# A change to a kernel

A Trainium2 kernel in raw Bass. Each change is traced through the code before it is run; then its result is given, and at the end why.

## The inputs

The reference program's inputs, by name, type and shape:

~~~text
x: float32 [64, 128, 256]
ctx_1024: float32 [64, 128, 256]
mask_BxS2_ik0: int32 [64, 128]
mask_BxS2_bk0: bool [64, 128]
L0_attn_in_proj_w: float32 [1312, 256]
L0_attn_conv_w: float32 [512, 1, 4]
L0_attn_conv_b: float32 [512]
L0_attn_A_log: float32 [32]
L0_attn_Dp: float32 [32]
L0_attn_dt_bias: float32 [32]
L0_attn_norm_w: float32 [512]
L0_attn_out_proj_w: float32 [256, 512]
L0_xattn_Wq: float32 [256, 256]
L0_xattn_bq: float32 [256]
L0_xattn_Wk: float32 [256, 256]
L0_xattn_bk: float32 [256]
L0_xattn_Wv: float32 [256, 256]
L0_xattn_bv: float32 [256]
L0_ffn_Wr: float32 [256, 16]
L0_ffn_Wg: float32 [16, 256, 128]
L0_ffn_Wu: float32 [16, 256, 128]
L0_ffn_Wd: float32 [16, 128, 256]
L0_ffn_Sg: float32 [256, 256]
L0_ffn_Su: float32 [256, 256]
L0_ffn_Sd: float32 [256, 256]
L1_attn_w_qkv: float32 [256, 768]
L1_attn_w_proj: float32 [256, 256]
L1_xattn_ln_x_w: float32 [256]
L1_xattn_ln_x_b: float32 [256]
L1_xattn_ln_l_w: float32 [256]
L1_xattn_ln_l_b: float32 [256]
L1_xattn_Wq: float32 [256, 512]
L1_xattn_Wkv: float32 [256, 1024]
L1_xattn_q_scale: float32 [64]
L1_xattn_k_scale: float32 [64]
L1_xattn_Wo: float32 [512, 256]
L1_xattn_ln_o_w: float32 [256]
L1_xattn_ln_o_b: float32 [256]
L1_ffn_weight: float32 [256, 256]
~~~

## The kernel

This version passes the check below. Parts that the changes do not touch are left out, as marked.

~~~python
from contextlib import ExitStack
import numpy as np
import concourse.bass as bass
from concourse import mybir
F32 = mybir.dt.float32
BF16 = mybir.dt.bfloat16
F16 = mybir.dt.float16
I32 = mybir.dt.int32
U32 = mybir.dt.uint32
U8 = mybir.dt.uint8
ACT = mybir.ActivationFunctionType
ALU = mybir.AluOpType
AX = mybir.AxisListType
NB, T, D = 64, 128, 256
P = 128
DC = D // P
DI, NH, HP, NS, NCONV = 512, 32, 16, 128, 4
IC = DI // P
AH, AW = 16, 16
NG = AH // 4
NE, FF, FS = 16, 128, 256
NBLK = NE + FS // FF
XH, XW = 8, 64
LN_EPS, RMS_EPS, L2_EPS, Q_EPS = 1e-5, 1e-5, 1e-12, 1e-8
MASK0 = 10000.0
NEG = -1e30
ROUND = 1.5 * 2.0 ** 23
CHAIN0, CHAIN1 = 38, 19
PCHAIN0, PCHAIN1 = 3, 9
def two_layers(nc, x_d, ctx_d, m0_d, m1_d, w_in, conv_w, conv_b, a_log, d_p, dt_bias, norm_w, w_out,
               wq0, bq0, wk0, bk0, wv0, bv0, w_r, w_g, w_u, w_d, s_g, s_u, s_d, w_qkv, w_proj,
               lnx_w, lnx_b, lnl_w, lnl_b, wq1, wkv1, q_sc, k_sc, wo1, lno_w, lno_b, w_tern, out_d):
    with ExitStack() as ctx:
        def sb(name, shape, dt=F32):
            return ctx.enter_context(nc.sbuf_tensor(name, shape, dt))
        PER = {}
        SEM = {}
        BASE = {"out_done": 16}
        def sig(name, per=1):
            SEM[name] = ctx.enter_context(nc.semaphore(name))
            PER[name] = per
        def share(names):
            sig(names[0], len(names))
            for k, n in enumerate(names):
                SEM[n], PER[n], BASE[n] = SEM[names[0]], len(names), k
        def at(name, b, k=1):
            return b * PER[name] + k + BASE.get(name, 0)
        Win = sb("Win", [P, DC, 2 * DI + 2 * NS + NH])
        Wout = sb("Wout", [P, IC, D])
        Wq0 = sb("Wq0", [P, DC, D])
# ... lines 51 to 65 left out
        Wql = sb("Wql", [P, DC, XH * XW])
        Wkvl = sb("Wkvl", [P, DC, 2 * XH * XW])
        Wol = sb("Wol", [P, IC, D])
        Wtq = sb("Wtq", [P, DC, D], BF16)
        wscale = sb("wscale", [P, 4])
        convw = sb("convw", [P, IC, NCONV])
        convb = sb("convb", [P, IC])
        normw = sb("normw", [P, IC])
        Aneg = sb("Aneg", [P, NH])
        Dpb = sb("Dpb", [P, NH])
        dtb = sb("dtb", [P, NH])
        qks = sb("qks", [P, 2])
        lnx = sb("lnx", [P, 2, DC])
        lnl = sb("lnl", [P, 2, DC])
        lno = sb("lno", [P, 2, D])
        ident = sb("ident", [P, P])
        identb = sb("identb", [P, P], BF16)
        triu = sb("triu", [P, P])
        strict = sb("strict", [P, P])
        causal = sb("causal", [P, 4, P], BF16)
        ones = sb("ones", [P, P])
        onesb = sb("onesb", [1, P], BF16)
        iota = sb("iota", [P, NE])
        half_pow = sb("half_pow", [P, XH])
        eps = sb("eps", [P, 2])
        x = sb("x", [P, D])
        ctx0 = sb("ctx0", [P, D])
        mask0i = sb("mask0i", [1, T], I32)
        mrow = sb("mrow", [P, NG, T], F16)
        big0 = sb("big0", [P, 6144])
        xn0 = sb("xn0", [P, D])
        xT0 = sb("xT0", [P, DC, T])
# ... lines 98 to 101 left out
        th0 = sb("th0", [P, DI])
        xs2 = sb("xs2", [P, IC, T])
        bcT = sb("bcT", [P, 2, T])
        cbm = sb("cbm", [P, T])
        dts = sb("dts", [P, 8, NH])
        xdt = sb("xdt", [P, DI])
        ss0 = sb("ss0", [P, 4])
# ... lines 109 to 143 left out
        A = [ctx.enter_context(nc.psum_tensor(f"A{i}", [P, 512], F32)) for i in range(4)]
        B = [ctx.enter_context(nc.psum_tensor(f"B{i}", [P, 512], F32)) for i in range(4)]
        def cut(t, at, c):
            return t[:, at:at + c * P].rearrange("p (c t) -> p c t", c=c)
        Wt = cut(big0, 0, 2 * DC).rearrange("p (c h) t -> p c (h t)", c=DC)
        y2 = xc[:, :, :].rearrange("p c t -> p (c t)")
        sq0 = xs2[:, :, :].rearrange("p c t -> p (c t)")
        xD, yT, ctxT, o0, x2 = th0, cut(xdt, 0, IC), cut(gz, 0, DC), xn0, x1
        QT0, KT0 = cut(big0, 4096, NG), cut(big0, 4608, DC)
        thf, hg, hh, hT = (big0[:, 512 * k:512 * k + 512] for k in range(4))
        QT1, KT1 = qlT, klT[:, 0, :].rearrange("p (c t) -> p c t", c=DC)
        sq1, qn = big1[:, 2048:2560], big1[:, 512:1024]
        kn = big1[:, 1024:2048].rearrange("p (c n) -> p c n", c=2)
        olT, o1, oT1, lT, fo, xf = cut(big1, 512, IC), xn1, xT1, xT1, l5, l5
        R = big0[:, 0:4096].rearrange("p (h t) -> p h t", t=T)
        Ed = [big0[:, 4096 + 512 * i:4608 + 512 * i].rearrange("p (h t) -> p h t", t=T) for i in range(2)]
        Mh = [big0[:, 5120 + 512 * i:5632 + 512 * i].rearrange("p (h t) -> p h t", t=T) for i in range(2)]
        Yt = big0[:, 0:1024]
        S0 = big0[:, 0:2048].rearrange("p (j g k) -> p j g k", j=4, g=NG)
        PT0 = big0[:, 2048:4096].rearrange("p (j g q) -> p j g q", j=4, g=NG)
        S1 = big1[:, 0:2048].rearrange("p (j g k) -> p j g k", j=4, g=NG)
        PT1 = big1[:, 2048:4096].rearrange("p (j g q) -> p j g q", j=4, g=NG)
        for n, per in (("x_in", 16), ("ctx0_in", 16), ("mask0_in", 16), ("ctx1_in", 16), ("mask1_in", 16), ("out_done", 16)):
            sig(n, per)
        for LNS in (("ln1", "ln2", "ln3"), ("ln4", "lnc", "ln5", "ln6", "lno", "ln7")):
            for what in ("var", "rstd", "xn"):
                share([f"{n}_{what}" for n in LNS])
            for what in ("Tps", "T"):
                share([f"{n}_{what}" for n in LNS if n not in ("ln5", "lno", "ln7")])
        for n, per in (("ip", 3), ("bcT", 1), ("xpad", 1), ("tz", 1), ("dt_abs", 1), ("dt_pre", 1),
                       ("dt_exp", 1), ("a", 1), ("R", 4), ("conv", 1), ("conv_th", 1), ("xs2", 1), ("CB", 1),
                       ("cbm", 1), ("xsT", 1), ("xdt", 1), ("arg", 8), ("E", 8), ("M", 8), ("Yk", 8), ("Yt", 2), ("Yb", 2), ("y2", 1), ("ss", 1),
                       ("rms", 1), ("yg", 1), ("yTps", 1), ("yT", 1), ("mamba", 1), ("x1", 1),
                       ("ctxTps", 1), ("ctxT", 1), ("mrow", 1), ("qk0", 3), ("q0c", 1), ("k0c", 1), ("v0c", 1), ("S0", 4), ("S0max", 4), ("P0", 4),
                       ("PT0ps", 4), ("PT0v", 2), ("PT0s", 2), ("PV0", 2), ("OT0", 1), ("x2", 1),
                       ("rout", 1), ("rmax", 1), ("rexp", 1), ("cw", 1), ("gu", 10), ("gth", 5), ("hh", 5),
                       ("hTps", 5), ("hT", 5), ("down", 1), ("x3", 1)):
            sig(n, per)
        for n, per in (("qk1", 3), ("q1c", 1), ("k1c", 1), ("v1c", 1), ("S1", 4), ("S1max", 4), ("P1", 4), ("PT1ps", 4), ("PT1v", 2), ("PT1s", 2), ("PV1", 2), ("OT1", 1),
                       ("o1", 1), ("oT1ps", 1), ("oT1", 1), ("proj1", 1), ("x4", 1), ("mrow1", 1),
# ... lines 184 to 193 left out
        for n in ("passed_SP", "passed_DVE", "passed_Pool"):
            sig(n)
        for n in ("w_in", "pads", "consts", "dve_setup", "act_setup", "pe_setup"):
            sig(n, 0)
        steps = {"dve0": 0, "dve1": 0, "pool0": 0, "pool1": 0}
        def link(eng, name, b, ins, bare=False):
            if name in steps:
                steps[name] += 1
            ins.then_inc(SEM[name], 1)
            eng.wait_ge(SEM[name], at(name, b, steps.get(name, 1)))
            if bare:
                eng.sem_inc(SEM[f"passed_{eng.engine.name}"], 1)
        def weave(gen0, gen1, order=None):
            gens = (gen0, gen1)
            come_to = [next(g, None) if g else None for g in gens]
            for layer, name in order or ORDER:
                while come_to[layer] == name:
                    come_to[layer] = next(gens[layer], None)
            assert come_to == [None, None], come_to
            for n in ("dve0", "dve1", "pool0", "pool1"):
                assert steps[n] in (0, PER[n]), (n, steps[n])
                steps[n] = 0
        def program(eng, first, layer0, layer1):
            weave(first(0), None, [(0, "ln1"), (0, "ln1a"), (0, "ln1n")])
            weave(layer0(0, 1), None)
            with eng.Fori(0, NB - 2) as i:
                weave(layer0(i + 1, i + 2), layer1(i))
            weave(layer0(NB - 1, None), layer1(NB - 2))
            weave(None, layer1(NB - 1))
        WOVEN = """
# ... lines 224 to 231 left out
        ORDER = [(k % 2, step) for k, run in enumerate(WOVEN.split("|")) for step in run.split()]
        Pl = big1[:, 0:2048].rearrange("p (k n) -> p k n", k=4)
        PTl = big1[:, 2048:4096].rearrange("p (k n) -> p k n", k=4)
        BANKS_DONE = (0, 2, 1, 3)
        def head_at(k, i):
            return 2 * (2 * (k % 2) + i) + k // 2
# ... lines 238 to 242 left out
            def load(dst, src, slow=False):
                nonlocal n_w
                sp.dma_start(dst, src, allow_slow_non_contiguous=slow).then_inc(SEM["w_in"], 16)
                n_w += 16
            def chunks(dst, src):
                load(dst[:, :, :], src.rearrange("(c p) n -> p c n", p=P))
# ... lines 249 to 288 left out
            def in0(b, first=False):
                if not first:
                    sp.wait_ge(SEM["x1"], at("x1", b, 0))
                sp.dma_start(x[:, :], x_d[bass.ds(b, 1)].rearrange("a p d -> (a p) d")).then_inc(SEM["x_in"], 16)
                if not first:
                    sp.wait_ge(SEM["ctxTps"], at("ctxTps", b, 0))
                sp.dma_start(ctx0[:, :], ctx_d[bass.ds(b, 1)].rearrange("a p d -> (a p) d")).then_inc(SEM["ctx0_in"], 16)
                if not first:
                    sp.wait_ge(SEM["mrow"], at("mrow", b, 0))
                sp.dma_start(mask0i[:, :], m0_d[bass.ds(b, 1), :]).then_inc(SEM["mask0_in"], 16)
            def in1(b, first=False):
                if not first:
                    sp.wait_ge(SEM["lnc_xn"], at("lnc_xn", b - 1))
                sp.dma_start(ctx1[:, :], ctx_d[bass.ds(b, 1)].rearrange("a p d -> (a p) d")).then_inc(SEM["ctx1_in"], 16)
                if not first:
                    sp.wait_ge(SEM["mrow1"], at("mrow1", b, 0))
                    sp.sem_inc(SEM["passed_SP"], 1)
                sp.dma_start(mask1i[:, :], m1_d[bass.ds(b, 1), :]).then_inc(SEM["mask1_in"], 16)
            def out1(b):
                sp.wait_ge(SEM["x6"], at("x6", b))
                sp.dma_start(out_d[bass.ds(b, 1)].rearrange("a p d -> (a p) d"), x6[:, :]).then_inc(SEM["out_done"], 16)
# ... lines 310 to 321 left out
        def _(pool):
# ... lines 323 to 329 left out
            g.memset(half_pow[:], -0.5)
            g.memset(eps[:, 0:1], LN_EPS)
            g.memset(eps[:, 1:2], 16.0 * RMS_EPS)
            g.memset(cw[:], 0.5)
            g.memset(onesb[:], 1.0)
            g.memset(causal[:], 0.0)
            g.memset(ident[:], 0.0)
            g.memset(identb[:], 0.0)
            g.memset(triu[:], 1.0)
            g.memset(strict[:], 1.0)
            g.memset(ones[:], 1.0).then_inc(SEM["pads"], 1)
            pool.wait_ge(SEM["pads"], 1)
            g.affine_select(out=ident[:, :], in_=ident[:, :], compare_op=ALU.not_equal, fill=1.0, base=0,
                            pattern=[[-1, P]], channel_multiplier=1)
            g.affine_select(out=identb[:, :], in_=identb[:, :], compare_op=ALU.not_equal, fill=1.0, base=0,
                            pattern=[[-1, P]], channel_multiplier=1)
            g.affine_select(out=triu[:, :], in_=triu[:, :], compare_op=ALU.is_ge, fill=0.0, base=0,
                            pattern=[[1, P]], channel_multiplier=-1)
            g.affine_select(out=strict[:, :], in_=strict[:, :], compare_op=ALU.is_gt, fill=0.0, base=0,
                            pattern=[[-1, P]], channel_multiplier=1)
            g.affine_select(out=causal[:, :, :], in_=causal[:, :, :], compare_op=ALU.is_ge, fill=NEG, base=0,
                            pattern=[[0, 4], [-1, P]], channel_multiplier=1)
            g.iota(iota[:, :], pattern=[[1, NE]], base=0, channel_multiplier=0,
                   allow_small_or_imprecise_dtypes=True).then_inc(SEM["consts"], 1)
            def rstd(n, mv, b, c):
                pool.wait_ge(SEM[f"{n}_var"], at(f"{n}_var", b))
                link(pool, c, b, g.tensor_tensor(mv[:, 2:3], mv[:, 1:2], eps[:, 0:1], ALU.add))
                g.tensor_tensor(mv[:, 3:4], mv[:, 2:3], half_pow[:, 0:1], ALU.pow).then_inc(SEM[f"{n}_rstd"], 1)
            def first(b):
                yield "ln1"
                rstd("ln1", mv0, b, "ln1_eps")
            def layer0(b, following):
                yield "cv1"
                pool.wait_ge(SEM["a"], at("a", b))
                for k in range(4):
                    h = slice(8 * k, 8 * k + 8)
                    g.tensor_tensor(R[:, h, :], triu[:, :].unsqueeze(1).broadcast_to([P, 8, T]),
                                    dts[:, 7, h].unsqueeze(2).broadcast_to([P, 8, T]), ALU.mult).then_inc(SEM["R"], 1)
                yield "y1"
                pool.wait_ge(SEM["ss"], at("ss", b))
                link(pool, "pool0", b, g.tensor_tensor(ss0[:, 1:2], ss0[:, 0:1], eps[:, 1:2], ALU.add))
                g.tensor_tensor(ss0[:, 2:3], ss0[:, 1:2], half_pow[:, 0:1], ALU.pow).then_inc(SEM["rms"], 1)
                yield "ln2"
                rstd("ln2", mv0, b, "pool0")
                yield "ln3"
                rstd("ln3", mv0, b, "pool0")
                if following is not None:
                    yield from first(following)
            def layer1(b):
# ... lines 379 to 382 left out
                def unit(k):
                    yield f"lq{k}"
                    pool.wait_ge(SEM["latss"], at("latss", b, k + 1))
                    link(pool, "pool1", b, g.tensor_tensor(l2[:, k, :], l2[:, k, :], half_pow[:, :], ALU.pow), bare=True)
                    g.tensor_scalar(l2[:, k, :], l2[:, k, :], 1.0 / L2_EPS, None, ALU.min).then_inc(SEM["latr"], 1)
                yield from unit(0)
                yield "ln5"
                rstd("ln5", mv1, b, "pool1")
                yield "ln6"
                rstd("ln6", mv1, b, "pool1")
                pool.wait_ge(SEM["ln5_xn"], at("ln5_xn", b))
                g.tensor_tensor(x4[:, :], x4[:, :], lno[:, 1, :], ALU.add).then_inc(SEM["x4b"], 1)
                yield from unit(1)
# ... lines 396 to 398 left out
                yield "ln7"
                rstd("ln7", mv1, b, "pool1")
            program(pool, first, layer0, layer1)
        @block.vector
        def _(dve):
            v = nc.vector
            dve.wait_ge(SEM["w_in"], loads[0])
            dve.wait_ge(SEM["consts"], 1)
            v.memset(x6[:], 0.0).then_inc(SEM["out_done"], 16)
            for c in range(IC):
                v.tensor_scalar(Wout[:, c, :], Wout[:, c, :], normw[:, c:c + 1], None, ALU.mult)
            dve.wait_ge(SEM["act_setup"], 1)
            v.tensor_scalar(Aneg[:, :], Aneg[:, :], -1.0, None, ALU.mult)
            for k in range(2):
                v.tensor_reduce(par[:, k:k + 1], ident[:, :].rearrange("p (a s w) -> p a s w", s=2, w=AW)[:, :, k, :], AX.XY, ALU.add)
            v.tensor_scalar(qks[:, 0:1], qks[:, 0:1], qks[:, 1:2], None, ALU.mult)
            v.tensor_reduce(wscale[:, 0:1], Wt[:, :, :], AX.XY, ALU.add, apply_absolute_value=True).then_inc(SEM["dve_setup"], 1)
            dve.wait_ge(SEM["pe_setup"], 1)
            dve.wait_ge(SEM["dve_setup"], 1)
            v.tensor_scalar(par[:, :], par[:, :], AW ** -0.5, None, ALU.mult)
            v.memset(mask_w[0:1, :], MASK0)
            v.tensor_scalar(wscale[:, 1:2], A[0][:, 0:1], 1.0 / (D * D), Q_EPS, ALU.mult, ALU.add).then_inc(SEM["dve_setup"], 1)
# ... lines 421 to 428 left out
            dve.wait_ge(SEM["dve_setup"], 5)
            v.tensor_scalar(Wtq[:, :, :], Wt[:, :, :], 1.0, -1.0, ALU.min, ALU.max)
            v.tensor_scalar(wscale[:, 3:4], wscale[:, 1:2], 1.0 / 127.0, None, ALU.mult).then_inc(SEM["dve_setup"], 1)
            dve.wait_ge(SEM["dve_setup"], 6)
            def norm(n, src, dst, st, mv, c, b, then):
                link(dve, c, b, v.bn_stats(st[:, :], src), bare=True)
                v.bn_aggr(mv[:, 0:2], st[:, :]).then_inc(SEM[f"{n}_var"], 1)
                yield then
                dve.wait_ge(SEM[f"{n}_rstd"], at(f"{n}_rstd", b))
                v.tensor_scalar(dst[:, :], src, mv[:, 0:1], mv[:, 3:4], ALU.subtract, ALU.mult).then_inc(SEM[f"{n}_xn"], 1)
            def scores(b, banks, S, mx, n):
                for j in range(4):
                    yield f"m{j}"
                    dve.wait_ge(SEM[f"S{n}"], at(f"S{n}", b, j + 1))
                    pj = banks[j][:, :].rearrange("p (g k) -> p g k", g=NG)
                    largest = v.tensor_reduce(mx[:, 4 * j:4 * j + 4], pj, AX.X, ALU.max, negate=True)
                    if j < 2:
                        link(dve, f"dve{n}", b, largest)
                        v.tensor_tensor(S[:, j, :, :], pj, mx[:, 4 * j:4 * j + 4].unsqueeze(2).broadcast_to([P, NG, T]),
                                        ALU.add).then_inc(SEM[f"S{n}max"], 1)
                    else:
                        largest.then_inc(SEM[f"S{n}max"], 1)
            def evac(b, banks, PT, n):
                for j in (0, 2):
                    yield f"t{j}"
                    dve.wait_ge(SEM[f"PT{n}ps"], at(f"PT{n}ps", b, j + 1))
                    v.tensor_copy(PT[:, j, :, :], banks[j][:, :].rearrange("p (g q) -> p g q", g=NG)).then_inc(SEM[f"PT{n}v"], 1)
            def headout(b, bank, rc, o, c):
                pv = bank[:, :].rearrange("p (h w) -> p h w", w=32)
                link(dve, c, b, v.reciprocal(rc[:, :].unsqueeze(2), pv[:, :, AW:AW + 1]))
                return v.tensor_tensor(o[:, :].rearrange("p (h w) -> p h w", w=AW), pv[:, :, 0:AW],
                                       rc[:, :].unsqueeze(2).broadcast_to([P, AH, AW]), ALU.mult)
            def first(b):
                yield "ln1"
                dve.wait_ge(SEM["x_in"], at("x_in", b, 16))
                yield from norm("ln1", x[:, :], xn0, st0, mv0, "ln1_st", b, "ln1a")
            def layer0(b, following):
                L = lambda ins, bare=False: link(dve, "dve0", b, ins, bare)
                yield "ip2"
                dve.wait_ge(SEM["ip"], at("ip", b, 2))
                v.tensor_tensor(dts[:, 0, :], A[3][:, 2 * T:2 * T + NH], dtb[:, :], ALU.add).then_inc(SEM["dt_pre"], 1)
                yield "ip3"
                dve.wait_ge(SEM["dt_exp"], at("dt_exp", b))
                u, s, s2, q = dts[:, 1, :], dts[:, 2, :], dts[:, 3, :], dts[:, 4, :]
                L(v.tensor_scalar(dts[:, 5, :], u, 2.0, None, ALU.add))
                L(v.reciprocal(dts[:, 5, :], dts[:, 5, :]))
                L(v.tensor_tensor(s, u, dts[:, 5, :], ALU.mult))
                L(v.tensor_tensor(s2, s, s, ALU.mult))
                L(v.tensor_scalar(q, s2, 1.0 / 15, None, ALU.mult))
                for k in (13, 11, 9, 7, 5, 3):
                    L(v.scalar_tensor_tensor(q, q, 1.0 / k, s2, ALU.add, ALU.mult))
                L(v.scalar_tensor_tensor(q, q, 1.0, s, ALU.add, ALU.mult))
                L(v.tensor_scalar(dts[:, 0, :], dts[:, 0, :], 0.0, None, ALU.max))
                L(v.scalar_tensor_tensor(dts[:, 6, :], q, 2.0, dts[:, 0, :], ALU.mult, ALU.add))
                v.tensor_tensor(dts[:, 7, :], dts[:, 6, :], Aneg[:, :], ALU.mult).then_inc(SEM["a"], 1)
                yield "cv1"
                dve.wait_ge(SEM["xpad"], at("xpad", b))
                for k in range(NCONV):
                    for c in range(IC):
                        src, wk = xpad[:, c, k:k + T], convw[:, c, k:k + 1]
                        if k == 0:
                            last = v.tensor_scalar(xc[:, c, :], src, wk, convb[:, c:c + 1], ALU.mult, ALU.add)
                        else:
                            last = v.scalar_tensor_tensor(xc[:, c, :], src, wk, xc[:, c, :], ALU.mult, ALU.add)
                    if k < NCONV - 1:
                        L(last)
                    else:
                        last.then_inc(SEM["conv"], 1)
                yield "cv2"
                dve.wait_ge(SEM["CB"], at("CB", b))
                v.tensor_tensor(cbm[:, :], A[0][:, 0:T], triu[:, :], ALU.mult).then_inc(SEM["cbm"], 1)
                dve.wait_ge(SEM["conv_th"], at("conv_th", b))
                v.scalar_tensor_tensor(xs2[:, :, :].rearrange("p c t -> p (c t)"), th0[:, :], 1.0,
                                       xc[:, :, :].rearrange("p c t -> p (c t)"), ALU.add, ALU.mult).then_inc(SEM["xs2"], 1)
                yield "cv3"
                dve.wait_ge(SEM["xsT"], at("xsT", b))
                heads = lambda t: t.rearrange("p (h w) -> p h w", w=HP)
                wide = lambda t: t.unsqueeze(2).broadcast_to([P, NH, HP])
                v.tensor_tensor(heads(xdt[:, :]), heads(A[1][:, :]), wide(dts[:, 6, :]), ALU.mult)
                v.tensor_tensor(heads(xD[:, :]), heads(A[1][:, :]), wide(Dpb[:, :]), ALU.mult).then_inc(SEM["xdt"], 1)
                for k in range(8):
                    yield f"ssd{k + 1}"
                    dve.wait_ge(SEM["E"], at("E", b, k + 1))
                    if k >= 2:
                        dve.wait_ge(SEM["Yk"], at("Yk", b, k - 1))
                    v.tensor_tensor(Mh[k % 2], Ed[k % 2], cbm[:, :].unsqueeze(1).broadcast_to([P, 4, T]),
                                    ALU.mult).then_inc(SEM["M"], 1)
                    if k == 0:
                        dve.wait_ge(SEM["tz"], at("tz", b))
                        v.scalar_tensor_tensor(gz[:, :], tz[:, :], 1.0, A[2][:, :], ALU.add, ALU.mult)
                yield "y1"
                for half in range(2):
                    dve.wait_ge(SEM["Yb"], at("Yb", b, half + 1))
                    o = slice(half * DI // 2, (half + 1) * DI // 2)
                    last = v.tensor_tensor(heads(y2[:, o]), A[1 + half][:, :].rearrange("p (h w) -> p h w", w=32)[:, :, 0:HP],
                                           heads(xD[:, o]), ALU.add)
# ... lines 525 to 527 left out
                dve.wait_ge(SEM["mask0_in"], at("mask0_in", b, 16))
                v.tensor_scalar(mrow[0:1, :, :], mask0i[:, :].unsqueeze(1).broadcast_to([1, NG, T]), 1.0, -1.0,
                                ALU.mult, ALU.add).then_inc(SEM["mrow"], 1)
                yield "y3h"
# ... lines 532 to 539 left out
                v.tensor_tensor(KT0[:, :, :], A[3][:, 0:D].rearrange("p (c k) -> p c k", c=DC),
                                bqk0[:, 1, :].unsqueeze(2).broadcast_to([P, DC, T]), ALU.add).then_inc(SEM["k0c"], 1)
                yield "qk3"
                dve.wait_ge(SEM["qk0"], at("qk0", b, 3))
# ... lines 544 to 555 left out
                dve.wait_ge(SEM["rout"], at("rout", b))
                v.tensor_reduce(rt[:, 0, 0:1], A[2][:, 0:NE], AX.X, ALU.max, negate=True).then_inc(SEM["rmax"], 1)
                yield "g0"
                dve.wait_ge(SEM["rexp"], at("rexp", b))
# ... lines 560 to 597 left out
            def layer1(b):
                L = lambda ins: link(dve, "dve1", b, ins)
# ... lines 600 to 619 left out
                def unit(k):
                    yield f"lq{k}"
                    dve.wait_ge(SEM["latsq"], at("latsq", b, k + 1))
                    v.tensor_reduce(l2[:, k, :], heads(sq1[:, :]), AX.X, ALU.add).then_inc(SEM["latss"], 1)
                    yield f"ln{k}u"
                    dve.wait_ge(SEM["latr"], at("latr", b, k + 1))
                    v.tensor_tensor(heads(dst[k]), heads((B[3], B[0], B[1])[k][:, :]), l2[:, k, :].unsqueeze(2).broadcast_to([P, XH, XW]),
                                    ALU.mult).then_inc(SEM["latn"], 1)
# ... lines 628 to 685 left out
        def _(act):
            s = nc.scalar
            act.wait_ge(SEM["w_in"], loads[0])
            s.activation(Aneg[:, :], Aneg[:, :], ACT.Exp).then_inc(SEM["act_setup"], 1)
            act.wait_ge(SEM["dve_setup"], 6)
            def copyT(n, bank, dst, b, wb=None):
                act.wait_ge(SEM[f"{n}_Tps"], at(f"{n}_Tps", b))
                pt = bank[:, 0:DC * T].rearrange("p (c t) -> p c t", c=DC)
                if wb is None:
                    s.activation(dst[:, :, :], pt, ACT.Copy).then_inc(SEM[f"{n}_T"], 1)
                else:
                    for c in range(DC):
                        last = s.activation(dst[:, c, :], pt[:, c, :], ACT.Identity, bias=wb[:, 1, c:c + 1], scale=wb[:, 0, c:c + 1])
                    last.then_inc(SEM[f"{n}_T"], 1)
            def attention(b, banks, QT, V, S, PT, mx, n):
# ... lines 701 to 710 left out
                else:
# ... lines 712 to 717 left out
                    act.wait_ge(SEM["qk1"], at("qk1", b, 3))
                    s.activation(V[:, :, 0:AW], banks[1][:, 0:D].rearrange("p (h w) -> p h w", w=AW), ACT.Copy).then_inc(SEM["v1c"], 1)
                for j in range(4):
                    yield f"m{j}"
# ... lines 722 to 729 left out
                for j in (1, 3):
                    yield f"t{j}"
                    act.wait_ge(SEM[f"PT{n}ps"], at(f"PT{n}ps", b, j + 1))
                    s.activation(PT[:, j, :, :], banks[j][:, :].rearrange("p (g q) -> p g q", g=NG), ACT.Copy).then_inc(SEM[f"PT{n}s"], 1)
                yield "pv3"
                act.wait_ge(SEM[f"PV{n}"], at(f"PV{n}", b))
                s.activation(S[:, 0, :, :], banks[0][:, :].rearrange("p (g q) -> p g q", g=NG), ACT.Copy).then_inc(SEM[f"OT{n}"], 1)
            def first(b):
                yield "ln1n"
                copyT("ln1", A[0], xT0, b)
            def layer0(b, following):
                yield "ip1"
                act.wait_ge(SEM["ip"], at("ip", b))
                s.activation(xpad[:, :, NCONV - 1:], A[1][:, :].rearrange("p (c t) -> p c t", c=IC), ACT.Copy).then_inc(SEM["xpad"], 1)
                yield "ip2"
                act.wait_ge(SEM["dt_pre"], at("dt_pre", b))
                s.activation(dts[:, 1, :], dts[:, 0, :], ACT.Abs).then_inc(SEM["dt_abs"], 1)
                s.activation(bcT[:, :, :], A[3][:, 0:2 * T].rearrange("p (c t) -> p c t", c=2), ACT.Copy).then_inc(SEM["bcT"], 1)
                act.wait_ge(SEM["dt_abs"], at("dt_abs", b))
                s.activation(dts[:, 1, :], dts[:, 1, :], ACT.Exp, scale=-1.0).then_inc(SEM["dt_exp"], 1)
                yield "ip3h"
                act.wait_ge(SEM["ip"], at("ip", b, 3))
                s.activation(tz[:, :], A[2][:, :], ACT.Tanh, scale=0.5).then_inc(SEM["tz"], 1)
                yield "cv2"
                act.wait_ge(SEM["conv"], at("conv", b))
                s.activation(th0[:, :], xc[:, :, :].rearrange("p c t -> p (c t)"), ACT.Tanh, scale=0.5).then_inc(SEM["conv_th"], 1)
                for k in range(8):
                    yield f"ssd{k}"
                    act.wait_ge(SEM["arg"], at("arg", b, k + 1))
                    if k >= 2:
                        act.wait_ge(SEM["M"], at("M", b, k - 1))
                    s.activation(Ed[k % 2], (A[0], A[3])[k % 2][:, :].rearrange("p (h t) -> p h t", t=T),
                                 ACT.Exp).then_inc(SEM["E"], 1)
                    if k == 5:
                        act.wait_ge(SEM["Yk"], at("Yk", b, 4))
                        s.activation(Yt[:, 0:512], A[1][:, :], ACT.Copy).then_inc(SEM["Yt"], 1)
                yield "ssd8"
                act.wait_ge(SEM["Yk"], at("Yk", b, 8))
                s.activation(Yt[:, 512:1024], A[2][:, :], ACT.Copy).then_inc(SEM["Yt"], 1)
                yield "y1"
                act.wait_ge(SEM["y2"], at("y2", b))
                s.activation(sq0[:, :], y2[:, :], ACT.Square, scale=2.0 * DI ** -0.5, accum_out=ss0[:, 0:1]).then_inc(SEM["ss"], 1)
                yield "y2"
                act.wait_ge(SEM["yTps"], at("yTps", b))
                s.activation(yT[:, :, :], A[0][:, :].rearrange("p (c t) -> p c t", c=IC), ACT.Copy).then_inc(SEM["yT"], 1)
                yield "ln2"
                act.wait_ge(SEM["ctxTps"], at("ctxTps", b))
                s.activation(ctxT[:, :, :], A[1][:, 0:DC * T].rearrange("p (c t) -> p c t", c=DC), ACT.Copy).then_inc(SEM["ctxT"], 1)
                yield "ln2n"
                copyT("ln2", A[0], xT0, b)
                yield from attention(b, A, QT0, V0, S0, PT0, mx0, 0)
                yield "ln3n"
                copyT("ln3", A[1], xT0, b)
                yield "r1"
                act.wait_ge(SEM["rmax"], at("rmax", b))
                s.activation(rt[:, 1, :], A[2][:, 0:NE], ACT.Exp, bias=rt[:, 0, 0:1], accum_out=rt[:, 0, 1:2]).then_inc(SEM["rexp"], 1)
                for k in range(5):
                    n = 4 if k < 4 else 2
                    yield f"g{k}h"
                    act.wait_ge(SEM["gu"], at("gu", b, 2 * k + 1))
                    if k >= 1:
                        act.wait_ge(SEM["hh"], at("hh", b, k))
                    s.activation(thf[:, 0:n * FF], A[0][:, 0:n * FF], ACT.Tanh, scale=0.5).then_inc(SEM["gth"], 1)
                    if k == 4 and following is not None:
                        yield from first(following)
                    yield f"e{k + 1}"
                    act.wait_ge(SEM["hTps"], at("hTps", b, k + 1))
                    s.activation(hT[:, 0:n * FF], A[2][:, 0:n * FF], ACT.Copy).then_inc(SEM["hT"], 1)
            def layer1(b):
                yield "ln4n"
                copyT("ln4", B[0], xT1, b)
                def square(k):
                    yield f"lq{k}"
                    act.wait_ge(SEM["lat"], at("lat", b, (1, 3, 4)[k]))
                    if k:
                        act.wait_ge(SEM["latss"], at("latss", b, k))
                    s.activation(sq1[:, :], (B[3], B[0], B[1])[k][:, :], ACT.Square).then_inc(SEM["latsq"], 1)
# ... lines 807 to 809 left out
                act.wait_ge(SEM["lat"], at("lat", b, 2))
                s.activation(Vl[:, 0, :], B[2][:, :], ACT.Copy).then_inc(SEM["Vl"], 1)
                yield "oT"
                act.wait_ge(SEM["oT1ps"], at("oT1ps", b))
                s.activation(oT1[:, :, :], B[1][:, 0:DC * T].rearrange("p (c t) -> p c t", c=DC), ACT.Copy).then_inc(SEM["oT1"], 1)
                yield "ln6n"
                copyT("ln6", B[1], lT, b, lnl)
# ... lines 817 to 819 left out
                act.wait_ge(SEM["lat"], at("lat", b, 5))
                s.activation(Vl[:, 1, :], B[2][:, :], ACT.Copy).then_inc(SEM["Vl"], 1)
                for k, (bank, dst) in enumerate(((B[3], klT[:, :, 0:T]), (B[0], qlT[:, :, :]), (B[1], klT[:, :, T:2 * T]))):
                    yield f"lT{k}"
                    act.wait_ge(SEM["qlTps"], at("qlTps", b, k + 1))
                    src = bank[:, :].rearrange("p (m t) -> p m t", m=4)
                    if k == 1:
                        s.activation(dst, src, ACT.Copy, scale=qks[:, 0:1]).then_inc(SEM["qlT"], 1)
                    else:
                        s.activation(dst, src, ACT.Copy).then_inc(SEM["qlT"], 1)
                yield "lP0"
                act.wait_ge(SEM["mxl"], at("mxl", b))
# ... lines 832 to 839 left out
                for k in (1, 3):
                    yield f"lt{k}"
                    act.wait_ge(SEM["PTlps"], at("PTlps", b, k + 1))
                    s.activation(PTl[:, k, :], B[k][:, :], ACT.Copy).then_inc(SEM["PTls"], 1)
                yield "lo"
                act.wait_ge(SEM["PVl"], at("PVl", b))
                s.activation(olT[:, :, :], B[0][:, :].rearrange("p (c t) -> p c t", c=IC), ACT.Copy).then_inc(SEM["olT"], 1)
                yield "aT"
                act.wait_ge(SEM["aqTps"], at("aqTps", b))
                s.activation(aqT[:, :, :], B[3][:, 0:T].bitcast(BF16).rearrange("p (c t) -> p c t", c=DC), ACT.Copy).then_inc(SEM["aqT"], 1)
            program(act, first, layer0, layer1)
        @block.tensor
        def _(pe):
            mm = nc.tensor.matmul
            pe.wait_ge(SEM["dve_setup"], 1)
            pe.wait_ge(SEM["consts"], 1)
            mm(A[0][:, 0:1], ones[:, :], wscale[:, 0:1], start=True, stop=True).then_inc(SEM["pe_setup"], 1)
            pe.wait_ge(SEM["dve_setup"], 6)
            def dot(out, lhs, rhs, n=DC):
                for c in range(n):
                    last = mm(out, lhs(c), rhs(c), start=c == 0, stop=c == n - 1)
                return last
            def dot_halves(step, out, lhs, rhs, n=DC):
                for c in range(n):
                    if c == n // 2:
                        yield f"{step}h"
                    last = mm(out, lhs(c), rhs(c), start=c == 0, stop=c == n - 1)
                return last
            def transposes(out, src, n):
                for c in range(n):
                    last = nc.tensor.transpose(out[:, c * P:(c + 1) * P], src[:, c * P:(c + 1) * P], ident[:, :])
                return last
            def lnT(n, src, bank, b):
                pe.wait_ge(SEM[f"{n}_xn"], at(f"{n}_xn", b))
                transposes(bank, src, DC).then_inc(SEM[f"{n}_Tps"], 1)
            def attention(b, banks, QT, KT, V, S, PT, n, causal_, meanwhile=()):
# ... lines 876 to 888 left out
                for g in range(NG):
                    if g:
                        yield f"S{g}"
                    for j in range(4):
                        r = slice(32 * j, 32 * j + 32)
                        last = mm(banks[j][:, g * T:(g + 1) * T], QT[r, g, :], KT[r, g // 2, :], start=False, stop=g == NG - 1)
                        if g == NG - 1:
                            last.then_inc(SEM[f"S{n}"], 1)
# ... lines 897 to 903 left out
                for j in range(4):
# ... lines 905 to 908 left out
                    for g in range(NG):
                        h = 8 * (g // 2) + 2 * j + g % 2
                        last = mm(banks[0][32 * (h % 4):32 * (h % 4) + AW + 1, h // 4 * T:(h // 4 + 1) * T], V[:, h, :], PT[:, j, g, :], start=True, stop=True)
                last.then_inc(SEM[f"PV{n}"], 1)
                yield from meanwhile
                yield "ot"
                pe.wait_ge(SEM[f"OT{n}"], at(f"OT{n}", b))
                transposes(banks[1], S[:, 0, :, :].rearrange("p g q -> p (g q)"), NG).then_inc(SEM[f"PV{n}"], 1)
            def arg(b, k):
                pe.wait_ge(SEM["R"], at("R", b, k // 2 + 1))
                if k >= 2:
                    pe.wait_ge(SEM["E"], at("E", b, k - 1))
                mm((A[0], A[3])[k % 2][:, :], strict[:, :], R[:, 4 * k:4 * k + 4, :], start=True, stop=True).then_inc(SEM["arg"], 1)
            def heads(bank, W, src):
                for k in range(DC):
                    last = dot(bank[:, k * T:(k + 1) * T], lambda c: W[:, c, k * P:(k + 1) * P], lambda c: src[:, c, :])
                return last
            def gate_up(b, k):
                cols = slice(4 * k * FF, min(4 * (k + 1), NBLK) * FF)
                n = cols.stop - cols.start
                if k >= 1:
                    pe.wait_ge(SEM["hh"], at("hh", b, k))
                last = yield from dot_halves(f"g{k}", A[0][:, 0:n], lambda c: xT0[:, c, :], lambda c: Wg[:, c, cols])
                last.then_inc(SEM["gu"], 1)
                yield f"u{k}"
                last = yield from dot_halves(f"u{k}", A[1][:, 0:n], lambda c: xT0[:, c, :], lambda c: Wu[:, c, cols])
                last.then_inc(SEM["gu"], 1)
            def first(b):
                yield "ln1n"
                lnT("ln1", xn0, A[0], b)
            def layer0(b, following):
                tok = lambda c: xT0[:, c, :]
                yield "ip1"
                pe.wait_ge(SEM["ln1_T"], at("ln1_T", b))
                for k in range(IC):
                    if k == 2:
                        yield "ip1b"
                    last = dot(A[1][:, k * T:(k + 1) * T], lambda c: Win[:, c, k * P:(k + 1) * P], tok)
                last.then_inc(SEM["ip"], 1)
                yield "ip2"
                if not isinstance(b, int) or b > 0:
                    pe.wait_ge(SEM["x3"], at("x3", b, 0))
                dot(A[3][:, 2 * T:2 * T + NH], tok, lambda c: Win[:, c, 2 * DI + 2 * NS:])
                for k in range(2):
                    last = dot(A[3][:, k * T:(k + 1) * T], lambda c: Win[:, c, 2 * DI + k * NS:2 * DI + (k + 1) * NS], tok)
                last.then_inc(SEM["ip"], 1)
                yield "ip3"
                last = yield from dot_halves("ip3", A[2][:, :], tok, lambda c: Win[:, c, DI:2 * DI])
                last.then_inc(SEM["ip"], 1)
                yield "cv1"
                pe.wait_ge(SEM["bcT"], at("bcT", b))
                mm(A[0][:, 0:T], bcT[:, 0, :], bcT[:, 1, :], start=True, stop=True).then_inc(SEM["CB"], 1)
                yield "cv3"
                pe.wait_ge(SEM["xs2"], at("xs2", b))
                transposes(A[1], xs2[:, :, :].rearrange("p c t -> p (c t)"), IC).then_inc(SEM["xsT"], 1)
                yield "ssd0"
                pe.wait_ge(SEM["cbm"], at("cbm", b))
                arg(b, 0)
                arg(b, 1)
                pe.wait_ge(SEM["xdt"], at("xdt", b))
                for k in range(8):
                    yield f"ssd{k + 1}"
                    if k < 6:
                        arg(b, k + 2)
                    pe.wait_ge(SEM["M"], at("M", b, k + 1))
                    for i in range(4):
                        h = 4 * k + i
                        last = mm(A[1 + k // 4][32 * i:32 * i + HP, (k % 4) * T:(k % 4 + 1) * T], xdt[:, h * HP:(h + 1) * HP], Mh[k % 2][:, i, :],
                                  start=True, stop=True)
                    last.then_inc(SEM["Yk"], 1)
                    if k in (5, 7):
                        if k == 7:
                            yield "y0"
                        half = k // 7
# ... lines 983 to 988 left out
                pe.wait_ge(SEM["yT"], at("yT", b))
                last = yield from dot_halves("y3", A[3][:, 0:D], lambda c: yT[:, c, :], lambda c: Wout[:, c, :], IC)
                last.then_inc(SEM["mamba"], 1)
                yield "ln2"
# ... lines 993 to 1002 left out
                yield "qk3"
                dot(A[1][:, 0:D], lambda c: ctxT[:, c, :], lambda c: Wv0[:, c, :]).then_inc(SEM["qk0"], 1)
                yield from attention(b, A, QT0, KT0, V0, S0, PT0, 0, False)
                yield "ln3n"
                lnT("ln3", xn0, A[1], b)
                yield "r1"
                pe.wait_ge(SEM["ln3_T"], at("ln3_T", b))
                dot(A[2][:, 0:NE], tok, lambda c: Wr[:, c, :]).then_inc(SEM["rout"], 1)
                yield "g0"
                yield from gate_up(b, 0)
# ... lines 1013 to 1035 left out
            def layer1(b):
# ... lines 1037 to 1045 left out
                yield "qk3"
                dot(B[1][:, 0:D], lambda c: xT1[:, c, :], lambda c: Wv1[:, c, :]).then_inc(SEM["qk1"], 1)
                KV = XH * XW
                lat = lambda c: lT[:, c, :]
                con = lambda c: cT[:, c, :]
                def context_keys():
                    yield "la1"
                    pe.wait_ge(SEM["lnc_T"], at("lnc_T", b))
                    last = yield from dot_halves("la1", B[3][:, :], con, lambda c: Wkvl[:, c, 0:KV])
                    last.then_inc(SEM["lat"], 1)
# ... lines 1056 to 1063 left out
                pe.wait_ge(SEM["oT1"], at("oT1", b))
                dot(B[0][:, 0:D], lambda c: oT1[:, c, :], lambda c: Wp1[:, c, :]).then_inc(SEM["proj1"], 1)
                yield "ln6n"
                lnT("ln6", xn1, B[1], b)
# ... lines 1068 to 1122 left out
                pe.wait_ge(SEM["aqT"], at("aqT", b))
                dot(B[2][:, D:2 * D], lambda c: aqT[:, c, :], lambda c: Wtq[:, c, :]).then_inc(SEM["tern"], 1)
            program(pe, first, layer0, layer1)
_INS = ['x', 'ctx_1024', 'mask_BxS2_ik0', 'mask_BxS2_bk0', 'L0_attn_in_proj_w', 'L0_attn_conv_w', 'L0_attn_conv_b',
# ... lines 1127 to 1131 left out
_TRANSPOSED = ('L0_attn_in_proj_w', 'L0_attn_out_proj_w', 'L0_xattn_Wq', 'L0_xattn_Wk', 'L0_xattn_Wv', 'L1_ffn_weight')
def kernel(**inputs):
# ... lines 1134 to 1139 left out
    for name in _INS:
# ... lines 1141 to 1147 left out
        args.append(nc.dram_tensor(f"in_{name}_dram", a.shape, _mybir.dt.from_np(a.dtype), kind="ExternalInput").ap())
    args.append(nc.dram_tensor("out_0_dram", (NB, T, D), F32, kind="ExternalOutput").ap())
# ... lines 1150 to 1153 left out
~~~

## The check

Each version is built for the chip and then run in the instruction-level simulator with its race detector on. The run must end, and the outputs must be finite and agree with the reference within bounds. A version can fail by a data race, a semaphore race, a deadlock, NaN or inf, wrong values, a read of memory that it has not written, or a refusal by the build. The simulator fills memory that was never written with NaN and refuses most reads of bytes that still belong to an earlier tile.

## Change 1, to the kernel above

~~~diff
--- before.py
+++ after.py
@@ -72,6 +72,7 @@
         convb = sb("convb", [P, IC])
         normw = sb("normw", [P, IC])
         Aneg = sb("Aneg", [P, NH])
+        Apos = sb("Apos", [P, NH])
         Dpb = sb("Dpb", [P, NH])
         dtb = sb("dtb", [P, NH])
         qks = sb("qks", [P, 2])
@@ -81,7 +82,8 @@
         ident = sb("ident", [P, P])
         identb = sb("identb", [P, P], BF16)
         triu = sb("triu", [P, P])
-        strict = sb("strict", [P, P])
+        aGL = sb("aGL", [P, 2, P])
+        pick = sb("pick", [P, 8])
         causal = sb("causal", [P, 4, P], BF16)
         ones = sb("ones", [P, P])
         onesb = sb("onesb", [1, P], BF16)
@@ -155,7 +157,9 @@
         sq1, qn = big1[:, 2048:2560], big1[:, 512:1024]
         kn = big1[:, 1024:2048].rearrange("p (c n) -> p c n", c=2)
         olT, o1, oT1, lT, fo, xf = cut(big1, 512, IC), xn1, xT1, xT1, l5, l5
-        R = big0[:, 0:4096].rearrange("p (h t) -> p h t", t=T)
+        R = big0[:, 0:8 * T].rearrange("p (h t) -> p h t", t=T)
+        GL = big0[:, 8 * T:10 * T].rearrange("p (k t) -> p k t", k=2)
+        spread = lambda k: aGL[:, k, :].rearrange("p (i r) -> p i r", i=4)[:, :, 8 * k:8 * k + 8].rearrange("p i (u j) -> p u i j", u=2)
         Ed = [big0[:, 4096 + 512 * i:4608 + 512 * i].rearrange("p (h t) -> p h t", t=T) for i in range(2)]
         Mh = [big0[:, 5120 + 512 * i:5632 + 512 * i].rearrange("p (h t) -> p h t", t=T) for i in range(2)]
         Yt = big0[:, 0:1024]
@@ -171,7 +175,7 @@
             for what in ("Tps", "T"):
                 share([f"{n}_{what}" for n in LNS if n not in ("ln5", "lno", "ln7")])
         for n, per in (("ip", 3), ("bcT", 1), ("xpad", 1), ("tz", 1), ("dt_abs", 1), ("dt_pre", 1),
-                       ("dt_exp", 1), ("a", 1), ("R", 4), ("conv", 1), ("conv_th", 1), ("xs2", 1), ("CB", 1),
+                       ("dt_exp", 1), ("a", 1), ("GLps", 1), ("GL", 1), ("R", 1), ("conv", 1), ("conv_th", 1), ("xs2", 1), ("CB", 1),
                        ("cbm", 1), ("xsT", 1), ("xdt", 1), ("arg", 8), ("E", 8), ("M", 8), ("Yk", 8), ("Yt", 2), ("Yb", 2), ("y2", 1), ("ss", 1),
                        ("rms", 1), ("yg", 1), ("yTps", 1), ("yT", 1), ("mamba", 1), ("x1", 1),
                        ("ctxTps", 1), ("ctxT", 1), ("mrow", 1), ("qk0", 3), ("q0c", 1), ("k0c", 1), ("v0c", 1), ("S0", 4), ("S0max", 4), ("P0", 4),
@@ -336,7 +340,8 @@
             g.memset(ident[:], 0.0)
             g.memset(identb[:], 0.0)
             g.memset(triu[:], 1.0)
-            g.memset(strict[:], 1.0)
+            g.memset(aGL[:], 0.0)
+            g.memset(pick[:], 0.0)
             g.memset(ones[:], 1.0).then_inc(SEM["pads"], 1)
             pool.wait_ge(SEM["pads"], 1)
             g.affine_select(out=ident[:, :], in_=ident[:, :], compare_op=ALU.not_equal, fill=1.0, base=0,
@@ -345,8 +350,12 @@
                             pattern=[[-1, P]], channel_multiplier=1)
             g.affine_select(out=triu[:, :], in_=triu[:, :], compare_op=ALU.is_ge, fill=0.0, base=0,
                             pattern=[[1, P]], channel_multiplier=-1)
-            g.affine_select(out=strict[:, :], in_=strict[:, :], compare_op=ALU.is_gt, fill=0.0, base=0,
-                            pattern=[[-1, P]], channel_multiplier=1)
+            for k in range(2):
+                g.memset(aGL[0:1, k, :].rearrange("p (i r) -> p i r", i=4)[:, :, 8 - 8 * k:16 - 8 * k], 1.0)
+            for i in range(8):
+                ins = g.affine_select(out=pick[:, :], in_=pick[:, :], compare_op=ALU.not_equal, fill=1.0, base=-(32 * (i // 2) + 8 * (i % 2)),
+                                      pattern=[[-1, 8]], channel_multiplier=1).then_inc(SEM["pads"], 1)
+                pool.wait_ge(SEM["pads"], i + 2)
             g.affine_select(out=causal[:, :, :], in_=causal[:, :, :], compare_op=ALU.is_ge, fill=NEG, base=0,
                             pattern=[[0, 4], [-1, P]], channel_multiplier=1)
             g.iota(iota[:, :], pattern=[[1, NE]], base=0, channel_multiplier=0,
@@ -360,11 +369,9 @@
                 rstd("ln1", mv0, b, "ln1_eps")
             def layer0(b, following):
                 yield "cv1"
-                pool.wait_ge(SEM["a"], at("a", b))
-                for k in range(4):
-                    h = slice(8 * k, 8 * k + 8)
-                    g.tensor_tensor(R[:, h, :], triu[:, :].unsqueeze(1).broadcast_to([P, 8, T]),
-                                    dts[:, 7, h].unsqueeze(2).broadcast_to([P, 8, T]), ALU.mult).then_inc(SEM["R"], 1)
+                pool.wait_ge(SEM["GL"], at("GL", b))
+                g.tensor_tensor(R[:, :, :], GL[:, 0, :].unsqueeze(1).broadcast_to([P, 8, T]),
+                                pick[:, :].unsqueeze(2).broadcast_to([P, 8, T]), ALU.mult).then_inc(SEM["R"], 1)
                 yield "y1"
                 pool.wait_ge(SEM["ss"], at("ss", b))
                 link(pool, "pool0", b, g.tensor_tensor(ss0[:, 1:2], ss0[:, 0:1], eps[:, 1:2], ALU.add))
@@ -408,6 +415,7 @@
             for c in range(IC):
                 v.tensor_scalar(Wout[:, c, :], Wout[:, c, :], normw[:, c:c + 1], None, ALU.mult)
             dve.wait_ge(SEM["act_setup"], 1)
+            v.tensor_scalar(Apos[:, :], Aneg[:, :], 1.0, None, ALU.mult)
             v.tensor_scalar(Aneg[:, :], Aneg[:, :], -1.0, None, ALU.mult)
             for k in range(2):
                 v.tensor_reduce(par[:, k:k + 1], ident[:, :].rearrange("p (a s w) -> p a s w", s=2, w=AW)[:, :, k, :], AX.XY, ALU.add)
@@ -480,7 +488,9 @@
                 L(v.scalar_tensor_tensor(q, q, 1.0, s, ALU.add, ALU.mult))
                 L(v.tensor_scalar(dts[:, 0, :], dts[:, 0, :], 0.0, None, ALU.max))
                 L(v.scalar_tensor_tensor(dts[:, 6, :], q, 2.0, dts[:, 0, :], ALU.mult, ALU.add))
-                v.tensor_tensor(dts[:, 7, :], dts[:, 6, :], Aneg[:, :], ALU.mult).then_inc(SEM["a"], 1)
+                by_strip = lambda t: t.rearrange("p (u i j) -> p u i j", u=2, i=4)
+                v.tensor_tensor(spread(0), by_strip(dts[:, 6, :]), by_strip(Aneg[:, :]), ALU.mult)
+                v.tensor_tensor(spread(1), by_strip(dts[:, 6, :]), by_strip(Apos[:, :]), ALU.mult).then_inc(SEM["a"], 1)
                 yield "cv1"
                 dve.wait_ge(SEM["xpad"], at("xpad", b))
                 for k in range(NCONV):
@@ -511,8 +521,8 @@
                     dve.wait_ge(SEM["E"], at("E", b, k + 1))
                     if k >= 2:
                         dve.wait_ge(SEM["Yk"], at("Yk", b, k - 1))
-                    v.tensor_tensor(Mh[k % 2], Ed[k % 2], cbm[:, :].unsqueeze(1).broadcast_to([P, 4, T]),
-                                    ALU.mult).then_inc(SEM["M"], 1)
+                    v.scalar_tensor_tensor(Mh[k % 2], Ed[k % 2], 1.0, cbm[:, :].unsqueeze(1).broadcast_to([P, 4, T]),
+                                           ALU.min, ALU.mult).then_inc(SEM["M"], 1)
                     if k == 0:
                         dve.wait_ge(SEM["tz"], at("tz", b))
                         v.scalar_tensor_tensor(gz[:, :], tz[:, :], 1.0, A[2][:, :], ALU.add, ALU.mult)
@@ -750,6 +760,9 @@
                 yield "ip3h"
                 act.wait_ge(SEM["ip"], at("ip", b, 3))
                 s.activation(tz[:, :], A[2][:, :], ACT.Tanh, scale=0.5).then_inc(SEM["tz"], 1)
+                yield "cv1"
+                act.wait_ge(SEM["GLps"], at("GLps", b))
+                s.activation(GL, A[3][:, 0:2 * T].rearrange("p (k t) -> p k t", k=2), ACT.Copy).then_inc(SEM["GL"], 1)
                 yield "cv2"
                 act.wait_ge(SEM["conv"], at("conv", b))
                 s.activation(th0[:, :], xc[:, :, :].rearrange("p c t -> p (c t)"), ACT.Tanh, scale=0.5).then_inc(SEM["conv_th"], 1)
@@ -915,10 +928,11 @@
                 pe.wait_ge(SEM[f"OT{n}"], at(f"OT{n}", b))
                 transposes(banks[1], S[:, 0, :, :].rearrange("p g q -> p (g q)"), NG).then_inc(SEM[f"PV{n}"], 1)
             def arg(b, k):
-                pe.wait_ge(SEM["R"], at("R", b, k // 2 + 1))
+                pe.wait_ge(SEM["R"], at("R", b))
                 if k >= 2:
                     pe.wait_ge(SEM["E"], at("E", b, k - 1))
-                mm((A[0], A[3])[k % 2][:, :], strict[:, :], R[:, 4 * k:4 * k + 4, :], start=True, stop=True).then_inc(SEM["arg"], 1)
+                rows, u = slice(32 * (k % 4), 32 * (k % 4) + 16), k // 4
+                mm((A[0], A[3])[k % 2][:, :], GL[rows, 1, :], R[rows, 4 * u:4 * u + 4, :], start=True, stop=True).then_inc(SEM["arg"], 1)
             def heads(bank, W, src):
                 for k in range(DC):
                     last = dot(bank[:, k * T:(k + 1) * T], lambda c: W[:, c, k * P:(k + 1) * P], lambda c: src[:, c, :])
@@ -958,6 +972,10 @@
                 yield "cv1"
                 pe.wait_ge(SEM["bcT"], at("bcT", b))
                 mm(A[0][:, 0:T], bcT[:, 0, :], bcT[:, 1, :], start=True, stop=True).then_inc(SEM["CB"], 1)
+                pe.wait_ge(SEM["a"], at("a", b))
+                for k in range(2):
+                    last = mm(A[3][:, k * T:(k + 1) * T], aGL[:, k, :], triu[:, :], start=True, stop=True)
+                last.then_inc(SEM["GLps"], 1)
                 yield "cv3"
                 pe.wait_ge(SEM["xs2"], at("xs2", b))
                 transposes(A[1], xs2[:, :, :].rearrange("p c t -> p (c t)"), IC).then_inc(SEM["xsT"], 1)
@@ -968,8 +986,9 @@
                 pe.wait_ge(SEM["xdt"], at("xdt", b))
                 for k in range(8):
                     yield f"ssd{k + 1}"
-                    if k < 6:
+                    if k in (0, 2, 4):
                         arg(b, k + 2)
+                        arg(b, k + 3)
                     pe.wait_ge(SEM["M"], at("M", b, k + 1))
                     for i in range(4):
                         h = 4 * k + i
~~~

### Trace

1. The hunks, in order.
   - `Apos` [P,NH] is added.
   - `strict` is replaced by `aGL` [P,2,P] and `pick` [P,8].
   - `R` shrinks to big0 columns 0:1024. `GL` is big0 1024:1280. `spread(k)` is a view of `aGL`.
   - Semaphores: `GLps` and `GL` are new with per 1, and `R` goes from 4 to 1.
   - Pool setup: memsets of `aGL` and `pick`, row-0 ones, and eight selects stepping `pads`.
   - Pool layer0: one product into `R`, waiting on `GL`.
   - DVE setup: `Apos` copied before `Aneg` is negated.
   - DVE ip3: two products into `aGL`.
   - DVE ssd: `M` becomes (Ed min 1) * cbm.
   - ACT: new step `cv1` copies A[3] 0:256 to `GL`.
   - PE: `arg` contracts 16 rows, two matmuls in A[3] at `cv1`, and args issued in pairs.

2. Space: 128 + 1024 + 32 - 512 = 672 bytes more per partition. The total cannot be formed because tensor lines are left out. Two more semaphores are small against the 256 on the core, of which some are reserved.

3. Setup on Pool. Do the row-0 ones meet the zero fill? `pool.wait_ge(SEM["pads"], 1)` stands between the full memset and `g.memset(aGL[0:1, k, :]...)`. Per 32-column strip, k=0 sets columns 8:16 and k=1 sets 0:8. `pads` is 1 after `ones`; select i=0 makes it 2 and the wait is i+2=2; i=7 makes it 9 and waits for 9. Each in-place select on `pick` is thus ordered. Select i puts a 1 where p = 32*(i//2)+8*(i%2)+c: i=0 gives rows 0..7, i=1 rows 8..15, i=7 rows 104..111. All of `pick` is written. `consts` comes after, and both DVE and PE wait for it.

4. Signs. `act_setup` covers the Exp. `Apos` takes exp(A_log), then `Aneg` is negated in place. The second overwrites only what the first reads. `Apos` is first read after later DVE setup waits. This likely closes.

5. Head mapping. `by_strip` reads head 16u+4i+j; `spread(k)` writes column 32i+8k+4u+j. In `arg(b, k)`, i=k%4 and u=k//4, so the head is 4k+j. For k=0 these are heads 0..3, for k=5 (i=1, u=1) 20..23, for k=7 28..31. These match `h = 4 * k + i` in the Y matmuls. The view has three free dimensions, which fits the three 3-D patterns the Trainium skill gives for tensor_tensor, if partitions are counted apart. `dts[:, 6, :]` is ordered by its `L(...)`.

6. Algebra. The GL matmul gives sum over p<=t of aGL[p,k,m]. Plane 0, rows 0..7 of a strip: cum[t]; rows 8..15: 1, since triu[0,t]=1. Plane 1: rows 0..7 are 1, rows 8..15 are -cum[t]. With `pick`, output (m, head c, t) is 1*cum[t] + (-cum[m])*1 = cum[t]-cum[m]. On t>=m this equals the old sum. On t<m the old result was 0, because `strict` and `triu` selected nothing; the new result is the sum of -a over t<p<=m, which is positive. That goes to step 12.

7. Operands of `arg`. Rows start at 0, 32, 64 or 96 with 16 rows, on both operands, and output is 128 by 512 in one bank. Could two row tiles meet in one bank? arg k and k+1 use A[0] and A[3]. arg k+2 returns to the bank of arg k only after `E` reaches k+1, which follows arg k's completion. The Y matmuls use A[1] and A[2]. No row-tile collision remains.

8. A[3] at cv1. Its old contents are read by ACT (`bcT`) and DVE (`dt_pre`). PE waits for `bcT`, then for `a`, which follows `dt_pre` through `dt_exp`. Both readers are finished. arg 1 overwrites A[3] after `R`, which follows `GL`, which follows ACT's read. The second `start=True` clears the bits of the first half but not its data, and nothing accumulates.

9. big0 reuse. Does `Yt` destroy `R` too early, now that R is read by all eight args? u=0 reads columns 0:512 for args 0..3; u=1 reads 512:1024 for args 4..7. ACT writes `Yt[:, 0:512]` at k=5 after `arg` count 6, so args 0..3 are finished. It writes 512:1024 at `ssd8`, after count 8. No early overwrite. For the next batch, PE waits for the previous `x3` at ip2 before the chain ip, dt_pre, a, GLps, GL, R, so the earlier thf/hg/hh users of these columns are behind it. Rewriting `aGL` comes long after its matmuls, by way of `GLps`, `GL`, `R`, `arg` and `E`.

10. Paired args, deadlock? PE k=0: arg 2 needs E>=1, arg 3 needs E>=2; ACT k=1 needs only arg>=2, so it proceeds. PE k=2: arg 5 needs E>=4; ACT k=3 needs arg>=4 and M>=2; M 2 needs E 2 only. PE k=4: arg 7 needs E>=6; ACT k=5 needs arg>=6, issued just before, and M>=4; M 4 needs Yk>=2, already issued. The Yt copy comes after that E, and needs Yk 4. No cycle is formed. PE's wait in step ssd{k+1} meets ACT's activation in the same step, which depends on earlier PE steps plus, inside a pair, the arg issued first.

11. The new ACT yield `cv1`: lines of WOVEN are left out. PE needs ip3h then cv1, DVE cv1 then cv2, so an order with those steps fits ip3h, cv1, cv2. The cross-engine chain at cv1 is DVE `a` (ip3), PE, ACT, Pool, with no return. `dve0` and `pool0` counts are unchanged.

12. Magnitude in the upper region. `s.activation(Ed[k % 2], ..., ACT.Exp)` now sees up to -sum(a) over 127 tokens. fp32 overflows when the argument exceeds about 88.7, meaning a mean dt*exp(A_log) near 0.70. softplus(0) is 0.69, and with exp(A_log) of 1 the sum is already 88; any head with a larger A or positive dt_pre passes it. Over 32 heads and 64 batches, an inf in `Ed` is likely unless the weights keep dt small; their values are not shown. Does it reach the output? `ALU.min` with 1.0 turns inf into 1, and cbm is 0 there, so M is 0 and finite. The output stays correct, but the inf is present in SBUF and in the result of an instruction. The passing kernel keeps every printed Exp argument bounded: `scale=-1.0` on Abs, negated maxima, and the old zero region. This one does not.

13. Precision: the difference of two fp32 prefix sums costs roughly 1e-4 for sums near a thousand. The diagonal cancels exactly, since the two products are exact negatives. This alone should not exceed the bounds.

14. Weighing. Ordering, banks, mapping and deadlock all close; the riskiest new access, `Yt` over `R`, is closed by the `arg` count. The one open fault is the Exp overflow in the t<m half, clamped only after it has been written. If non-finite values on the way are refused, the first failure is there; if only outputs count, the version passes. With typical decay sizes the inf is likely to occur, so the forecast leans slightly towards that failure.

Verdict before the run: it produces NaN or inf (chance of passing: 47 in 100).

### Result

The version produced NaN or inf.

~~~text
NonfiniteError: dt.float32@A0_set:[[512, 128], [1, 512]]_acted has 340 nonfinite elements, 0.518798828125%
~~~

## Trying a fix

Step 12 of the trace found this fault. The message's `A0_set`, [128, 512] and `_acted` are the Exp of bank `A[0]` into `Ed`; 340 of 65536 elements, 0.5188 percent, overflowed before `ALU.min` ran. The argument must be masked for t<m in PSUM, where `causal` and `identb` can supply it.

~~~diff
--- before.py
+++ after.py
@@ -933,5 +933,7 @@
                     pe.wait_ge(SEM["E"], at("E", b, k - 1))
                 rows, u = slice(32 * (k % 4), 32 * (k % 4) + 16), k // 4
-                mm((A[0], A[3])[k % 2][:, :], GL[rows, 1, :], R[rows, 4 * u:4 * u + 4, :], start=True, stop=True).then_inc(SEM["arg"], 1)
+                bank = (A[0], A[3])[k % 2]
+                mm(bank[:, :], causal[:, 0, :], identb[:, :].unsqueeze(1).broadcast_to([P, 4, T]), start=True, stop=False)
+                mm(bank[:, :], GL[rows, 1, :], R[rows, 4 * u:4 * u + 4, :], start=False, stop=True).then_inc(SEM["arg"], 1)
             def heads(bank, W, src):
                 for k in range(DC):
~~~

The opener puts `causal[t, m]` at (m, t): `NEG` for t<m and zero elsewhere, so Exp yields zero there and valid sums stay unchanged. It follows the same waits, and `arg` rises only after the second matmul. No storage or semaphore is added. The risks are the step-0 moving operand, the full-row matmul before a row-tile matmul in one bank, and a rounding or ordering fault hidden by the overflow. These look modest. Chance of passing: 82 in 100.

The patched version passed the check.

The run confirms that masking t<m in PSUM before the Exp removes the overflow, and the broadcast moving operand passed too; the version was not run on a chip. The patch cures the fault. It keeps the 16-row contraction, and each `arg` gains a 128-row matmul. "The argument must be masked" is too strong: a DVE min with 0 on the bank before `ACT.Exp`, with its own signal, would also bound it.

## Why change 1 failed

The rule that decides the case is that this check also refuses a non-finite result of an activation on the way, not only one in the outputs. It comes from the message, which refuses what ACT wrote and not what reached `out_d`. Before the change the product of `strict` and `triu` kept the masked half at 0, so no later clamp was needed.

On a chip the code's own clamp yields 1 times a zero of `cbm`, so the output would likely be right and only the checker objects; this was not run.

The trace in hindsight. The forecast was right. Step 12 decided it; its weight sizes were a guess that the message settles, as it settles the doubt whether an intermediate inf is refused. One sentence in step 12 is false: "keeps every printed Exp argument bounded". The setup line `s.activation(Aneg[:, :], Aneg[:, :], ACT.Exp)` takes raw weights with no bound.

Step 10 also slips in detail, though its conclusion holds: the `arg` count of 6 that ACT k=5 needs comes from arg 5, issued at PE k=2 and not just before, and no activation that a pair waits for needs the first arg of that same pair. Step 11 rested on the left-out WOVEN lines. The patched version keeps the paired args and the `Yt` reuse unchanged, which supports the conclusions of steps 9 and 10 in the simulator.

To carry over. When a masked pairwise exponent is refactored into a difference of prefix sums, bound the argument in the masked half before the Exp; a min or a zero mask applied afterwards does not stop the overflow from being written.
